# A change to a kernel

A Trainium2 kernel in raw Bass. Each change is traced through the code before it is run; then its result is given, and at the end why.

## The inputs

From the reference program:

~~~python
kernel_name = 'mk_gps_d2_gnn_r16_1be55d'
~~~

The reference program's inputs, by name, type and shape:

~~~text
x: float32 [625, 768]
src: int32 [10000]
dst: int32 [10000]
edge_type_8: int32 [10000]
L0_gnn_W1: float32 [8, 768, 768]
L0_gnn_root1: float32 [768, 768]
L0_gnn_b1: float32 [768]
L0_gnn_W2: float32 [8, 768, 768]
L0_gnn_root2: float32 [768, 768]
L0_gnn_b2: float32 [768]
L0_mix_W_qkv: float32 [768, 2304]
L0_mix_b_qkv: float32 [2304]
L0_mix_W_proj: float32 [768, 768]
L0_mix_b_proj: float32 [768]
L0_mix_random_features: float32 [256, 64]
L0_ffn_Wg: float32 [768, 8]
L0_ffn_bg: float32 [8]
L0_ffn_W1: float32 [8, 768, 192]
L0_ffn_b1: float32 [8, 192]
L0_ffn_W2: float32 [8, 192, 384]
L0_ffn_b2: float32 [8, 384]
L0_ffn_W3: float32 [8, 384, 768]
L0_ffn_b3: float32 [8, 768]
L1_gnn_W1: float32 [768, 1024]
L1_gnn_a_src1: float32 [4, 256]
L1_gnn_a_dst1: float32 [4, 256]
L1_gnn_b1: float32 [1024]
L1_gnn_g1: float32 [1024]
L1_gnn_be1: float32 [1024]
L1_gnn_Wr1: float32 [768, 1024]
L1_gnn_br1: float32 [1024]
L1_gnn_W2: float32 [1024, 768]
L1_gnn_a_src2: float32 [1, 768]
L1_gnn_a_dst2: float32 [1, 768]
L1_gnn_b2: float32 [768]
L1_gnn_g2: float32 [768]
L1_gnn_be2: float32 [768]
L1_gnn_Wr2: float32 [1024, 768]
L1_gnn_br2: float32 [768]
L1_mix_w_qkv: float32 [768, 2304]
L1_mix_w_proj: float32 [768, 768]
L1_mix_ln_in_g: float32 [768]
L1_mix_ln_in_b: float32 [768]
L1_mix_ln_out_g: float32 [768]
L1_mix_ln_out_b: float32 [768]
L1_ffn_router_w: float32 [768, 8]
L1_ffn_router_b: float32 [8]
L1_ffn_w1: float32 [8, 768, 1152]
L1_ffn_b1: float32 [8, 1152]
L1_ffn_w2: float32 [8, 1152, 768]
L1_ffn_b2: float32 [8, 768]
~~~

## The kernel

This version passes the check below. Parts that the changes do not touch are left out, as marked.

~~~python
from contextlib import ExitStack
import concourse.bass as bass
from concourse import mybir
F32 = mybir.dt.float32
F32R = mybir.dt.float32r
I32 = mybir.dt.int32
I16 = mybir.dt.int16
U16 = mybir.dt.uint16
U32 = mybir.dt.uint32
BF16 = mybir.dt.bfloat16
ALU = mybir.AluOpType
ACT = mybir.ActivationFunctionType
AX = mybir.AxisListType
ds = bass.ds
P = 128
# ... lines 16 to 21 left out
EDGES = 10000
EDGE_ROWS = 125
EDGE_COLS = EDGES // EDGE_ROWS
RELS = 8
DIM = 768
KD = DIM // P
# ... lines 28 to 33 left out
GROUPS = RELS * TILES
# ... lines 35 to 38 left out
SLOT = P
HOTS = 4
SLOTS = -(-((EDGES + GROUPS * (SLOT - 1)) // SLOT) // HOTS) * HOTS
assert HOTS % 2 == 0 and CHUNKS <= SLOTS
# ... lines 43 to 79 left out
        self.eng, self.sem, self.before, self.n = eng, sem, 0, 0
# ... lines 81 to 87 left out
        self.before, self.n = self.start + per * i, 0
    def leave(self, times):
        assert self.n == self.per, (self.n, self.per)
        self.before, self.n = self.start + self.per * times, 0
def build(nc, a, out):
    with ExitStack() as ctx:
# ... lines 94 to 97 left out
        def sem(name):
            return ctx.enter_context(nc.semaphore(name))
# ... lines 100 to 107 left out
        sorted_dram = dram("edges_sorted", (P * SLOTS, 1), I32)
        slot_rows_dram = dram("slot_rows", (XSLOTS * SLOT_ROWS, DIM), F32)
        slot_out_dram = [dram(f"slot_out{n}", (XSLOTS * SLOT_ROWS, DIM), F32) for n in range(2)]
# ... lines 111 to 113 left out
        X = keep("x_rows", [P, TILES, DIM], F32)
# ... lines 115 to 127 left out
        ident = keep("ident", [P, P], F32)
# ... lines 129 to 136 left out
        bias_rows = keep("bias_rows", [P, 2, DIM], F32)
        bias_row = [bias_rows[:, s, :] for s in range(2)]
        stage = [bias_rows[:, k // 2, k % 2 * WCOL:(k % 2 + 1) * WCOL] for k in range(STAGES)]
        ps = ctx.enter_context(nc.psum_tensor("banks", [P, 8, BANK], F32))
        graph = ExitStack()
        gr, _ = allocator(graph)
        srcl_f = gr("srcl_f", [P, SLOTS], F32)
        dst_f = gr("dst_f", [P, SLOTS], F32)
        dst_iota = gr("dst_iota", [P, COLS], I16)
        slot_group = gr("slot_group", [1, SLOTS], I32)
# ... lines 147 to 150 left out
        qk_bias = er("qk_bias", [P, 2 * KD], F32)
        sorted_sb = er("sorted_sb", [P, SLOTS], I32)
        part_i = er("part_i", [P, SLOTS], I32)
        zero_row = er("zero_row", [P, DIM], F32)
        pos_i = er("pos_i", [EDGE_ROWS, EDGE_COLS], I32)
        code_i = er("code_i", [EDGE_ROWS, EDGE_COLS], I32)
        with ExitStack() as here:
            srt, _ = allocator(here)
            XN = srt("xn_rows", [P, TILES, DIM], F32)
        with ExitStack() as here:
# ... lines 161 to 167 left out
            with ExitStack() as sorting:
                srt, _ = allocator(sorting)
                onehot_g = srt("onehot_g", [EDGE_ROWS, GROUPS, EDGE_COLS], F32)
                restart = srt("restart", [EDGE_ROWS, GROUPS, EDGE_COLS], F32)
                rank = srt("rank", [EDGE_ROWS, GROUPS, EDGE_COLS], F32)
                src_i = srt("src_i", [EDGE_ROWS, EDGE_COLS], I32)
                dst_i = srt("dst_i", [EDGE_ROWS, EDGE_COLS], I32)
                typ_i = srt("typ_i", [EDGE_ROWS, EDGE_COLS], I32)
                tile_i = srt("tile_i", [EDGE_ROWS, EDGE_COLS], I32)
                low_i = srt("low_i", [EDGE_ROWS, EDGE_COLS], I32)
                sub_i = srt("sub_i", [EDGE_ROWS, EDGE_COLS], I32)
                spot_i = srt("spot_i", [EDGE_ROWS, EDGE_COLS], I32)
                group_f = srt("group_f", [EDGE_ROWS, EDGE_COLS], F32)
                pos_f = srt("pos_f", [EDGE_ROWS, EDGE_COLS], F32)
# ... lines 182 to 194 left out
                group_of = srt("group_of", [EDGE_ROWS, 1], F32)
                fill_i = srt("fill_i", [P, SLOTS], I32)
# ... lines 197 to 210 left out
        ACC = rg("acc_rows", [P, TILES, DIM], F32)
# ... lines 212 to 225 left out
        XN1 = wide[:, :, 0:DIM]
        count = lt("count", [P, TILES, COLS], U16)
        absent = lt("absent", [P, TILES, COLS], BF16)
        with ExitStack() as here:
            ma, _ = allocator(here)
            Q, K, V = [ma(n, [P, TILES, DIM], F32) for n in ("q_rows", "k_rows", "v_rows")]
            XM = Q
            out_gain, out_shift, square = [ma(n, [P, DIM], F32) for n in ("out_gain", "out_shift", "square")]
# ... lines 234 to 256 left out
        with ExitStack() as here:
# ... lines 258 to 260 left out
            XL2 = [g22("xl2", [P, TILES, DIM])]
            a_row2 = [g2(f"a_row2_{k}", [P, DIM], F32) for k in range(2)]
            diag = [bias_row[0][:, 0:COLS], g_e[1]]
        late.close()
        with ExitStack() as here:
# ... lines 266 to 316 left out
            combT = scoresT
            gate_raw = fe("gate_raw", [P, KD, EXPERTS], F32)
            with ExitStack() as first:
                XE = allocator(first)[0]("xe_rows", [P, TILES, DIM], F32)
                out_b = allocator(first)[0]("out_b", [EXPERTS, DIM], F32)
            h_rows = fe("h_rows", [P, HID1], F32)
            slot_in = [fe(f"slot_in{s}", [P, DIM], F32) for s in range(2)]
            hT = fe2("hT", [P, HC1, P])
            y_rows = bias_row
            mixer_in = fe("mixer_in", [P, 2, DIM], F32)
            in_gain, in_shift = [mixer_in[:, k, :] for k in range(2)]
        raw_ready = sems("raw_ready", 2)
        hi_ready = sem("hi_ready")
        unit_ready = sem("unit_ready")
        unit_used = sem("unit_used")
        x_in, edges_in, rf_in = sem("x_in"), sem("edges_in"), sem("rf_in")
        bias_in = sem("bias_in")
        pad_zero, consts, masks = sem("pad_zero"), sem("consts"), sem("masks")
        vec_order = sem("vec_order")
        ln_var = sem("ln_var")
        ln_std = sem("ln_std")
        rows_ready = sem("rows_ready")
        tr_full = sem("tr_full")
        tr_hi = sem("tr_hi")
        tr_done = sem("tr_done")
# ... lines 342 to 354 stand in the diff
        C_full, C_hi, C_done = sem("mixC_full"), sem("mixC_hi"), sem("mixC_done")
        adj_zero = sem("adj_zero")
        dst_ready = sem("dst_ready")
        hot = sem("hot")
        apart_ready = sem("apart_ready")
        hot_b = sem("hot_b")
        slot_full = sem("slot_full")
        slot_done = sem("slot_done")
        a_ready = sem("a_ready")
        part_full, part_hi, part_lo = sem("part_full"), sem("part_hi"), sem("part_lo")
        back_hi = sem("back_hi")
        part_out = sems("part_out", STAGES)
        part_in = sems("part_in", BACKS)
        cnt_ready = sem("cnt_ready")
        agg_full, agg_used = sem("agg_full"), sem("agg_used")
        ends = {e: sem(f"{e}_end") for e in ("pe", "act", "vec")}
        gate_in = sem("gate_in")
        gate_split = sem("gate_split")
        gate_full = sem("gate_full")
        scoresT_ready = sem("scoresT_ready")
        gate_arg = sem("gate_arg")
        gate_exp = sem("gate_exp")
        comb_ready = sem("comb_ready")
        comb_full = sem("comb_full")
        combT_ready = sem("combT_ready")
# ... lines 380 to 433 left out
        U_SKIP = [U_XL[0] + GHEADS, U_XL[1] + DIM // GCOL]
        LAYERS = [[(KD, P, HID0), (HC0, HP0, HID0B), (HB0, P, DIM)], [(KD, P, HID1), (HC1, P, DIM)]]
# ... lines 436 to 474 left out
        RF_BANK, SORT_BANK, GROUP_BANK = 7, 1, 4
        assert SLOTS <= EDGE_ROWS
# ... lines 477 to 481 left out
        PR_FFN = [4 * SET, PR_SKIP[1] + DIM // GCOL * TILES]
# ... lines 483 to 489 left out
        GAT = [(GHEADS, 1, KD), (1, DIM // GCOL, GAT1 // P)]
        SKIPS = DIM // GCOL * TILES
# ... lines 492 to 502 left out
        def slots_beside(n):
            return range(n * SLOTS // CHUNKS, (n + 1) * SLOTS // CHUNKS)
# ... lines 505 to 508 left out
        def mm3(pe, dst, s, m, start, stop, after=None):
# ... lines 510 to 554 left out
        def _(sp):
            def load(u, src):
                if not (isinstance(u.n, int) and u.n < 2):
                    sp.wait_ge(unit_ready, u.n - 1)
                rows, k, n = src.shape
                dst = raw[u.slot][0:rows, 0:k * n].rearrange("p (k n) -> p k n", k=k)
                sp.dma_start(dst, src).then_inc(raw_ready[u.slot], 16)
            def store():
                for t in range(FULL):
                    sp.wait_ge(rows_done, t + 1)
                    sp.dma_start(out[t * P:(t + 1) * P, :], X[:, t, :]).then_inc(stored, 16)
                sp.wait_ge(rows_done, TILES)
                for rows in EVEN_ROWS:
                    sp.dma_start(out[FULL * P + rows.start:FULL * P + rows.stop, :], X[rows, FULL, :]).then_inc(stored, 16)
                sp.wait_ge(stored, 16 * (FULL + len(EVEN_ROWS)))
            for t, n in ((src_i, "src"), (dst_i, "dst"), (typ_i, "edge_type_8")):
                sp.dma_start(t[:, :], a[n].rearrange("(p c) -> p c", p=EDGE_ROWS)).then_inc(edges_in, 16)
            x = a["x"]
            sp.dma_start(X[:, 0:FULL, :], x[0:FULL * P, :].rearrange("(t p) d -> p t d", p=P)).then_inc(x_in, 16)
            sp.wait_ge(pad_zero, 1)
            for rows in EVEN_ROWS:
                sp.dma_start(X[rows, FULL, :], x[FULL * P + rows.start:FULL * P + rows.stop, :]).then_inc(x_in, 16)
            qkv = a["L0_mix_W_qkv"].rearrange("(k p) (s o) -> p k s o", p=P, s=3)
            for c in range(2):
                load(Unit(U_V + c), qkv[:, :, 2, wcols(c)])
# ... lines 580 to 587 stand in the diff
            def pair_load(first, name):
# ... lines 589 to 594 stand in the diff
            for h in range(2):
                relation_load(0, h)
            for h in range(HALVES):
                if h + 2 < HALVES:
                    relation_load(0, h + 2)
                if h == HALVES - 1:
                    for k in range(STAGES):
                        sp.wait_ge(part_out[k], 16 * len(range(k, TILES, STAGES)))
                    back_load(0)
                for t in range(TILES):
                    n = h * TILES + t
                    sp.wait_ge(part_hi, n + 1)
                    sp.dma_start(product_dram[h, :, t * WCOL:(t + 1) * WCOL], stage[n % STAGES]).then_inc(part_out[n % STAGES], 16)
            for k in range(STAGES):
                sp.wait_ge(part_out[k], 16 * len(range(k, BACKS * TILES, STAGES)))
            sp.wait_ge(part_full, CHUNKS)
            for h in range(1, BACKS):
                back_load(h)
            pair_load(U_ROOT2, "L0_gnn_root2")
            for k in range(STAGES):
                sp.wait_ge(part_out[k], 16 * (CHUNKS // STAGES))
            for h in range(BACKS, HALVES):
                sp.wait_ge(agg_full, TILES * (h - BACKS + 1))
                back_load(h)
            for h in range(HALVES):
                relation_load(1, h)
            sp.wait_ge(c_added, RELS - 1)
            sp.dma_start(count_dram, adj[:, 0:TILES, :].rearrange("p t c -> p (t c)")).then_inc(c_out, 16)
            def expert_loads(n, weights):
                placed_seen = False
                for u, (l, v, j) in enumerate(UNITS[n]):
                    rows, k, cols = unit_size(n, u)
                    s = u % RAWS
                    if v >= EXPERTS and not placed_seen:
                        sp.wait_ge(placed, 2 * (n + 1))
                        placed_seen = True
                    expert = v if v < EXPERTS else sp.value_load(slot_expert[0:1, v:v + 1], min_val=0, max_val=EXPERTS - 1)
                    sp.wait_ge(e_lo[n], u + 1)
                    sp.dma_start(RAW4[s][0:rows, 0:k * cols].rearrange("p (k n) -> p k n", k=k),
# ... lines 634 to 638 left out
            sp.wait_ge(e_lo[0], RAWS + SPLITS[0])
            with sp.Fori(0, 3) as i:
# ... lines 641 to 644 left out
            for layer in range(2):
                units = DIM // GCOL if layer else GHEADS
# ... lines 647 to 654 left out
        def _(pool):
# ... lines 656 to 660 left out
                hi, lo = at(W[s], slice(0, rows), slice(0, n))
                pool.tensor_tensor(hi, raw[s][0:rows, 0:n], zero_col[0:rows, :].broadcast_to([rows, n]), ALU.add).then_inc(hi_ready, 1)
                pool.wait_ge(hi_ready, u.n + 1)
                pool.tensor_tensor(lo, raw[s][0:rows, 0:n], f32(hi), ALU.subtract).then_inc(unit_ready, 1)
            def split_rest(first, times, per, n):
                with pool.Fori(0, times) as i:
                    for c in range(per):
                        split(Unit(first + c, i, per), n)
            pool.memset(X[:, FULL, :], 0.0).then_inc(pad_zero, 1)
            pool.memset(ident[:, :], 0.0).then_inc(consts, 1)
            pool.memset(eps_col[:, :], EPS).then_inc(consts, 1)
            pool.iota(iota_g[:, :], [[1, GROUPS]], base=0, channel_multiplier=0, allow_small_or_imprecise_dtypes=True).then_inc(consts, 1)
            pool.iota(iota_s[:, :], [[0, 1]], base=0, channel_multiplier=1, allow_small_or_imprecise_dtypes=True).then_inc(consts, 1)
            pool.memset(before[:, :], 0.0).then_inc(consts, 1)
            pool.memset(ones_f[:, :], 1.0).then_inc(consts, 1)
            pool.memset(f32(ones_r[:, :]), 1.0).then_inc(consts, 1)
            pool.memset(ones_g[:, :], 1.0).then_inc(consts, 1)
            pool.memset(fill_i[:, :], -1).then_inc(consts, 1)
            pool.memset(zero_col[:, :], 0.0).then_inc(consts, 1)
            pool.memset(restart[:, :, 1:EDGE_COLS], 1.0).then_inc(consts, 1)
            pool.memset(restart[:, :, 0:1], 0.0).then_inc(consts, 1)
            pool.iota(dst_iota[:, :], [[1, COLS]], base=0, channel_multiplier=0, allow_small_or_imprecise_dtypes=True).then_inc(consts, 1)
            pool.memset(zero_row[:, :], 0.0).then_inc(consts, 1)
            pool.wait_ge(consts, 14)
            pool.affine_select(out=ident[:, :], in_=ident[:, :], compare_op=ALU.not_equal, fill=1.0, base=0,
# ... lines 686 to 692 stand in the diff
                                        in_=code_i[:, c:c + 1], in_offset=None).then_inc(scattered, 16)
            split_rest(U_ROOT1, 1, 2, UNIT)
            after_phase(pool, 1)
            pool.memset(words(adj[:, GROUPS // 2:GROUPS, :]), 0).then_inc(adj_zero, 1)
            pool.wait_ge(unit_ready, U_ROOT2)
            split_rest(U_ROOT2, 1, 2, UNIT)
            split_rest(U_REL[1], RELS, 2, UNIT)
            def expert_rows(n):
                pool.memset(in_bias_f[:, :], 0.0).then_inc(consts, 1)
                pool.iota(iota_e[:, :], [[1, EXPERTS]], base=0, channel_multiplier=0, allow_small_or_imprecise_dtypes=True).then_inc(consts, 1)
                pool.iota(iota_m[:, :], [[1, MORE]], base=0, channel_multiplier=0, allow_small_or_imprecise_dtypes=True).then_inc(consts, 1)
                pool.memset(ones_e[:, :], 1.0).then_inc(consts, 1)
                pool.memset(restart_e[:, :, 1:CHOICES], 1.0).then_inc(consts, 1)
                pool.memset(restart_e[:, :, 0:1], 0.0).then_inc(consts, 1)
                pool.memset(before_e[:, :], 0.0).then_inc(consts, 1)
                pool.iota(iota_p[:, :], [[0, 1]], base=0, channel_multiplier=1, allow_small_or_imprecise_dtypes=True).then_inc(consts, 1)
                pool.memset(is_node[:, :], 0.0).then_inc(consts, 1)
                pool.iota(pad_place[:, :], [[-1, CHOSEN]], base=PAD_FROM + CHOSEN * LAST, channel_multiplier=-CHOSEN,
                          allow_small_or_imprecise_dtypes=True).then_inc(consts, 1)
                pool.wait_ge(consts, 14 + 10 * (n + 1))
                pool.affine_select(out=is_node[:, :], in_=is_node[:, :], compare_op=ALU.is_ge, fill=1.0, base=-LAST,
                                   pattern=[[0, 1]], channel_multiplier=1).then_inc(masks, 1)
                pool.affine_select(out=pad_place[:, :], in_=pad_place[:, :], compare_op=ALU.is_ge, fill=0.0, base=-LAST,
                                   pattern=[[0, CHOSEN]], channel_multiplier=1).then_inc(masks, 1)
                pool.affine_select(out=before_e[:, :], in_=before_e[:, :], compare_op=ALU.is_ge, fill=1.0, base=0,
# ... lines 718 to 749 left out
        def _(act):
            def std_of(n):
                act.activation(warm[:, n:n + 1], eps_col[:, :], ACT.Sqrt)
                act.wait_ge(ln_var, TILES * (n + 1))
                act.activation(std[:, :], mv[:, :, 1], ACT.Sqrt, bias=eps_col[:, :]).then_inc(ln_std, 1)
            def transposes_hi(start, kd=KD):
                for t in range(TILES):
                    tile_hi(start, t, kd)
            def tile_hi(start, t, kd=KD):
                for i, ks in enumerate(groups_of(kd)):
                    g = start + t * len(groups_of(kd)) + i
                    (into, k), n = chunk_of(ks[0]), len(ks)
                    act.wait_ge(tr_full, g + 1)
                    act.activation(into[0][:, k:k + n, t * P:(t + 1) * P], ps[:, tr_bank(g), 0:n * P].rearrange("p (k n) -> p k n", k=n),
                                   ACT.Copy).then_inc(tr_hi, 1)
            def unit_hi(n):
                u = Unit(n)
                act.wait_ge(raw_ready[u.slot], u.loads)
                if n >= 2:
                    act.wait_ge(unit_used, n - 1)
                act.activation(W[u.slot][0][:, 0:unit_cols(n)], raw[u.slot][:, 0:unit_cols(n)], ACT.Copy).then_inc(hi_ready, 1)
            def value_hi(j):
                col, t = j // TILES, j % TILES
                act.wait_ge(prod_used, PR_V0 + j + 1)
                act.activation(value_cols(col, t, 0), by_head(v_f[j % 2]), ACT.Copy).then_inc(v_hi, 1)
            for h in range(2):
# ... lines 776 to 785 stand in the diff
            transposes_hi(TR_0)
            unit_hi(U_V + 1)
            act.wait_ge(consts, 14)
            act.dma_start(slot_rows_dram.rearrange("(s p) d -> p s d", p=P), zero_row[:, :].unsqueeze(1).broadcast_to([P, XSLOTS, DIM])).then_inc(cleared, 16)
            for j in range(SET):
                value_hi(j)
                if j == TILES + 1:
                    unit_hi(U_MIX)
            def projection(n, j):
                act.wait_ge(A_full, 4 * j + 2 * n + 2)
                act.activation(halves((kT, qT)[n][0][:, :]), ps[:, (K_BANKS, Q_BANKS)[n], 0:HALF], ACT.Identity,
                               bias=qk_bias[:, (1 - n) * KD + j:(1 - n) * KD + j + 1]).then_inc(A_hi, 1)
            def key_features(j, n):
                t = KEY_TILES[n]
                act.wait_ge(B_full, 5 * j + n + 1)
                act.activation(phi_k[0][:, :, t, :].rearrange("p s t m -> p s (t m)"), ps[:, KEY_BANKS[n], 0:(t.stop - t.start) * FEATS],
                               ACT.Relu).then_inc(B_hi, 1)
            def query_features(j, g):
                half, m = g // 2, g % 2
# ... lines 805 to 810 stand in the diff
                    key_features(j, n)
                unit_hi(U_MIX + 2 * j + 2)
                projection(1, j)
                act.wait_ge(B_full, 5 * j + 4)
                act.activation(kvT_f, ps[:, O_BANKS.start, 0:2 * FEATS], ACT.Copy).then_inc(B_hi, 1)
                for g in range(2):
                    query_features(j, g)
                unit_hi(U_MIX + 2 * j + 3)
                query_features(j, 2)
                if j + 1 < PAIRS:
                    projection(0, j + 1)
                query_features(j, 3)
                act.wait_ge(C_full, 5 * j + 5)
                act.activation(halves(attnT[0][:, j, :]), ps[:, O_BANKS, 0:HALF], ACT.Copy, scale=MIX0_SCALE).then_inc(C_hi, 1)
            act.wait_ge(cleared, 16)
            end_phase(act, "act", 1)
            act.dma_start(bias_row[0][:, :], a["L0_gnn_b1"].partition_broadcast(P)).then_inc(bias_in, 16)
            act.dma_start(bias_row[1][:, :], a["L0_gnn_b2"].partition_broadcast(P)).then_inc(bias_in, 16)
            act.wait_ge(dst_ready, 1)
            def one_hot(s):
                k, i = s % HOTS, s // 2
                if i >= 2:
                    act.wait_ge(hot_b, i - 1)
                if s >= HOTS:
                    act.wait_ge(slot_full, s - HOTS + 1)
# ... lines 836 to 867 left out
            for n in range(CHUNKS):
                part_rows_hi(0, n)
                for s in slots_beside(n):
                    if s % 2 == 1 and s + HOTS < SLOTS:
# ... lines 872 to 876 left out
            act.wait_ge(slot_done, SLOTS)
# ... lines 878 to 1098 left out
        def _(vec):
            order = Order(vec, vec_order)
            def row_stats(src, t, width=DIM):
# ... lines 1102 to 1105 left out
            def normalise(n, src, dst, ready=True, width=DIM, gain=None, shift=None, counted=False):
# ... lines 1107 to 1163 left out
            every = [EDGE_ROWS, GROUPS, EDGE_COLS]
            vec.wait_ge(edges_in, 48)
# ... lines 1166 to 1179 left out
            vec.wait_ge(rf_hi, 1)
            vec.tensor_tensor(rfT[1][:, :], ps[:, RF_BANK, 0:FEATS], f32(rfT[0][:, :]), ALU.subtract).then_inc(rf_lo, 1)
# ... lines 1182 to 1191 left out
            vec.tensor_copy(in_row[:, :], rank[:, :, EDGE_COLS - 1]).then_inc(sort_row, 1)
# ... lines 1193 to 1206 left out
                        value_lo(j - 1)
                value_lo(last - 1)
            vec.wait_ge(bias_in, 32)
            values(0, 3)
            vec.wait_ge(sort_sum, 2)
            order.step(vec.tensor_scalar(need_i[:, :], ps[0:EDGE_ROWS, SORT_BANK, GROUPS:2 * GROUPS], float(SLOT - 1), None, ALU.add))
            order.wait()
            order.step(vec.tensor_scalar(need_s[:, :], need_i[:, :], SLOT.bit_length() - 1, None, ALU.arith_shift_right))
            order.wait()
            order.step(vec.tensor_copy(need_f[:, :], need_s[:, :]))
            order.wait()
            order.step(vec.tensor_tensor_scan(slot_end[:, :], ones_g[:, :], need_f[:, :], 0.0, ALU.mult, ALU.add))
            order.wait()
            order.step(vec.tensor_tensor(slot_base[:, :], slot_end[:, :], need_f[:, :], ALU.subtract))
            order.step(vec.tensor_scalar(past[:, :], slot_end[:, :], iota_s[:, :], None, ALU.is_le))
            order.wait()
            order.step(vec.scalar_tensor_tensor(offset_g[:, :], slot_base[:, :], float(SLOT), ps[0:EDGE_ROWS, SORT_BANK, 0:GROUPS], ALU.mult, ALU.add))
            vec.tensor_reduce(group_of[:, :], past[:, :], AX.X, ALU.add).then_inc(group_ready, 1)
            order.wait()
            order.step(vec.scalar_tensor_tensor(rank[:, :, :], rank[:, :, :], -1.0, offset_g[:, :].unsqueeze(2).broadcast_to(every), ALU.add, ALU.add))
            values(3, 6)
            order.wait()
            order.step(vec.tensor_tensor(rank[:, :, :], rank[:, :, :], onehot_g[:, :, :], ALU.mult))
            values(6, 8)
# ... lines 1231 to 1237 stand in the diff
                t = (kT, qT)[n]
                vec.wait_ge(A_hi, 2 * j + n + 1)
                vec.scalar_tensor_tensor(halves(t[1][:, :]), ps[:, (K_BANKS, Q_BANKS)[n], 0:HALF], qk_bias[:, (1 - n) * KD + j:(1 - n) * KD + j + 1],
                                         halves(f32(t[0][:, :])), ALU.add, ALU.subtract).then_inc(A_done, 1)
            def key_features(j, n):
                t = KEY_TILES[n]
                hi, lo = [part[:, :, t, :].rearrange("p s t m -> p s (t m)") for part in phi_k]
                vec.wait_ge(B_hi, 4 * j + n + 1)
                vec.scalar_tensor_tensor(lo, ps[:, KEY_BANKS[n], 0:(t.stop - t.start) * FEATS], 0.0, f32(hi), ALU.max, ALU.subtract).then_inc(B_done, 1)
            def query_features(j, g):
                half, m = g // 2, g % 2
                hi, lo = at(phi_qT, slice(None), m, slice(None), cols_half(half))
                vec.wait_ge(C_hi, 5 * j + g + 1)
                vec.scalar_tensor_tensor(lo, ps[:, QUERY_BANKS[m], 0:HALF], 0.0, f32(hi), ALU.max, ALU.subtract).then_inc(C_done, 1)
            def keys_values(j):
                of_hi, of_lo = kv_parts(O_BANKS.start + 1)
                part = kv_part.rearrange("p (s m d) -> p s m d", s=2, m=2)
                vec.wait_ge(B_full, 5 * j + 5)
                order.step(vec.tensor_copy(part, of_lo))
                order.wait()
                order.step(vec.tensor_tensor(part, of_hi, part, ALU.add))
                order.wait()
# ... lines 1260 to 1265 stand in the diff
            order.wait()
            order.step(vec.tensor_scalar(low_i[:, :], spot_i[:, :], P - 1, None, ALU.bitwise_and))
            order.step(vec.tensor_scalar(sub_i[:, :], spot_i[:, :], 7, None, ALU.arith_shift_right))
# ... lines 1269 to 1275 stand in the diff
                for n in range(3):
                    key_features(j, n)
                unit_lo(U_MIX + 2 * j + 2)
                projection(1, j)
                for g in range(2):
                    query_features(j, g)
                keys_values(j)
                unit_lo(U_MIX + 2 * j + 3)
                query_features(j, 2)
                if j + 1 < PAIRS:
                    projection(0, j + 1)
                query_features(j, 3)
                hi, lo = [halves(t[:, j, :]) for t in attnT]
# ... lines 1289 to 1295 stand in the diff
            order.step(vec.tensor_scalar(sorted_sb[:, :], sorted_sb[:, :], 1023, None, ALU.bitwise_and))
            order.wait()
            vec.tensor_copy(dst_f[:, :], sorted_sb[:, :]).then_inc(dst_ready, 1)
            order.wait()
            vec.wait_ge(dst_ready, 1)
            add_products(PR_PROJ, X)
            end_phase(vec, "vec", 1)
            def one_hot(s):
                k = s % HOTS
                ins = vec.tensor_scalar(src_hot[k][:, :], dst_iota[:, 0:P], srcl_f[:, s:s + 1], None, ALU.is_equal)
                if s % 2 == 0:
                    ins = vec.tensor_scalar(dst_hot[k][:, :], dst_iota[:, :], dst_f[:, s:s + 1], None, ALU.is_equal)
                ins.then_inc(hot, 1)
            def add_slot(s):
                g = vec.value_load(slot_group[0:1, s:s + 1], min_val=0, max_val=GROUPS - 1)
                if s > 0:
                    vec.wait_ge(slot_done, s)
                block_of = adj[:, ds(g, 1), :].rearrange("p g (h c) -> p (g h) c", h=2)
                vec.wait_ge(slot_full, s + 1)
                vec.tensor_tensor(block_of, block_of, ps[:, 2 * (s % 2):2 * (s % 2) + 2, 0:HALF], ALU.add).then_inc(slot_done, 1)
            def split_lo(u):
                vec.wait_ge(hi_ready, u.n + 1)
                vec.tensor_tensor(W[u.slot][1][:, :], raw[u.slot][:, :], f32(W[u.slot][0][:, :]), ALU.subtract).then_inc(unit_ready, 1)
            def part_rows_lo(n):
                h, t = n // TILES, n % TILES
# ... lines 1321 to 1363 left out
            for n in range(CHUNKS):
                for s in slots_beside(n):
                    add_slot(s)
                    if s + HOTS < SLOTS:
# ... lines 1368 to 1615 left out
            for t in range(TILES):
                own = csum[:, t, t * P:(t + 1) * P]
                vec.tensor_tensor(own, own, ident[:, :], ALU.add).then_inc(c_ready, 1)
# ... lines 1619 to 1656 left out
            def gat(layer):
# ... lines 1658 to 1679 left out
                def diagonal(h):
# ... lines 1681 to 1690 left out
                    for t in range(TILES):
                        vec.tensor_scalar(diag[layer][:, t * P:(t + 1) * P], ident[:, :], alpha[0][h % 2][:, t:t + 1], None, ALU.mult).then_inc(diag_ready, 1)
# ... lines 1693 to 1732 left out
                def output_row(t):
                    row = wide[:, t, 0:DIM].rearrange("p (c n) -> p c n", c=2)
# ... lines 1735 to 1738 left out
                def norm_row(t):
                    vec.wait_ge(o_used, seen + t + 1)
                    row_stats(wide, t, DIM)
# ... lines 1742 to 1745 left out
                    order.step(vec.scalar_tensor_tensor(wide[:, t, 0:DIM], wide[:, t, 0:DIM], mv[:, t, 0:1], bias_row[1][:, :], ALU.subtract, ALU.mult))
                def add_row(t):
# ... lines 1748 to 1751 left out
                    order.step(vec.scalar_tensor_tensor(X[:, t, :], wide[:, t, 0:DIM], rstd[:, t:t + 1], X[:, t, :], ALU.mult, ALU.add))
# ... lines 1753 to 1841 left out
        def _(pe):
            def transposes(start, src, ready=None, kd=KD):
                g = start
                for t in range(TILES):
                    if ready is not None:
                        pe.wait_ge(rows_ready, ready + t + 1)
                    for ks in groups_of(kd):
                        if g >= 8:
                            pe.wait_ge(tr_done, g - 7)
                        for k in ks:
                            ins = pe.transpose(ps[:, g % 8, (k - ks[0]) * P:(k - ks[0] + 1) * P], src[:, t, k * P:(k + 1) * P], ident[:, :])
                        ins.then_inc(tr_full, 1)
                        g += 1
                return g
            def products(start, first, act_of, kd=KD, units=2, cols=WCOL):
                g = start
                for c in range(units):
                    pe.wait_ge(unit_ready, first + c + 1)
                    w = unit_view((first + c) % 2, kd, cols)
                    for t in range(TILES):
                        if g >= 8:
                            pe.wait_ge(prod_used, g - 7)
                        for k in range(kd):
                            act_t, m = act_of(k)
                            ins = mm3(pe, ps[:, g % 8, 0:cols], at(act_t, slice(None), m, slice(t * P, (t + 1) * P)), at(w, slice(None), k),
                                      k == 0, k == kd - 1, unit_used if c > 0 and t == 0 and k == 0 else None)
                        ins.then_inc(prod_full, 1)
                        g += 1
                used()
# ... lines 1871 to 1880 stand in the diff
                pe.wait_ge(unit_ready, U_V + c + 1)
                w = unit_view((U_V + c) % 2, KD, WCOL)
                for t in tiles:
                    j = c * TILES + t
                    pe.wait_ge(tr_done, TR_0 + max(2 * (t + 1), v_bank(j) + 1 + (8 if v_bank(j) < 2 else 0)))
                    if j >= 8:
                        pe.wait_ge(prod_used, PR_V0 + j - 7)
                    for k in range(KD):
                        act_t, m = chunk_of(k)
                        ins = mm3(pe, ps[:, v_bank(j), 0:WCOL], at(act_t, slice(None), m, slice(t * P, (t + 1) * P)), at(w, slice(None), k), k == 0, k == KD - 1)
                    ins.then_inc(prod_full, 1)
            values(range(EARLY), 0)
            pe.wait_ge(sort_row, 1)
            pe.wait_ge(consts, 12)
            pe.wait_ge(tr_done, TR_0 + SET)
            pe.matmul(ps[0:EDGE_ROWS, SORT_BANK, 0:GROUPS], before[0:EDGE_ROWS, 0:EDGE_ROWS], in_row[:, :], start=True, stop=True).then_inc(sort_sum, 1)
            pe.matmul(ps[0:EDGE_ROWS, SORT_BANK, GROUPS:2 * GROUPS], ones_f[0:EDGE_ROWS, 0:EDGE_ROWS], in_row[:, :], start=True, stop=True).then_inc(sort_sum, 1)
            values(range(EARLY, TILES), 0)
            used()
            values(range(2), 1)
            pe.wait_ge(group_ready, 1)
            values(range(2, TILES), 1)
            used()
            def projection(n, j, half):
# ... lines 1905 to 1918 left out
                return ins
            def key_features(j, n, unit_done=False):
                tiles = KEY_TILES[n]
                for t in range(tiles.start, tiles.stop):
                    i = t - tiles.start
                    ins = heads3(KEY_BANKS[n], slice(i * FEATS, (i + 1) * FEATS), at(kT, slice(None), slice(t * P, (t + 1) * P)), rfT,
                                 unit_done and i == 0)
                ins.then_inc(B_full, 1)
            def query_features(j, g, unit_done=False):
                half, m = g // 2, g % 2
                heads3(QUERY_BANKS[m], slice(0, HALF), at(rfT, slice(None), slice(m * P, (m + 1) * P)), at(qT, slice(None), cols_half(half)),
                       unit_done).then_inc(C_full, 1)
            def keys_values(j):
                for s in range(2):
                    for t in range(TILES):
                        rows_of = slice(0, LAST if t == FULL else P)
                        for h in range(2):
                            ins = pe.matmul(ps[:, O_BANKS.start, s * FEATS:(s + 1) * FEATS], attnT[s][rows_of, j, t * P:(t + 1) * P],
                                            phi_k[h][rows_of, s, t, :], start=(t == 0 and h == 0), stop=(t == FULL and h == 1))
                            if s == 0 and t == 0 and h == 0:
                                ins.then_inc(unit_used, 1)
                ins.then_inc(B_full, 1)
            def attention(j, half):
                for s in range(2):
                    for m in range(2):
# ... lines 1944 to 1950 stand in the diff
            for j in range(PAIRS):
                pe.wait_ge(A_done, 2 * j + 1)
                if j > 0:
                    pe.wait_ge(C_done, 5 * (j - 1) + 3)
                key_features(j, 0, j == 0)
                key_features(j, 1)
                if j > 0:
                    pe.wait_ge(C_done, 5 * (j - 1) + 4)
                else:
                    pe.wait_ge(prod_used, PR_V0 + SET)
                projection(1, j, 0)
                pe.wait_ge(B_done, 4 * j + 1)
                key_features(j, 2)
                projection(1, j, 1)
                if j == 0:
                    pe.wait_ge(v_lo, SET)
                else:
                    pe.wait_ge(C_done, 5 * j)
                pe.wait_ge(B_done, 4 * j + 3)
                keys_values(j)
                pe.wait_ge(A_done, 2 * j + 2)
                query_features(j, 0)
                query_features(j, 1)
                pe.wait_ge(B_hi, 4 * j + 4)
                for g in range(4):
                    ins = pe.transpose(ps[:, O_BANKS.start + 1, g * P:(g + 1) * P], kvT_f[:, g * P:(g + 1) * P], ident[:, :])
# ... lines 1977 to 2045 left out
            pe.wait_ge(slot_done, SLOTS)
# ... lines 2047 to 2058 left out
            def experts(n):
# ... lines 2060 to 2067 left out
                for t in range(TILES):
                    ins = pe.transpose(ps[:, 2, t * EXPERTS:(t + 1) * EXPERTS], scoresT[:, t * P:(t + 1) * P], ident[0:EXPERTS, 0:EXPERTS])
# ... lines 2070 to 2080 left out
                for t in range(TILES):
                    ins = pe.transpose(ps[0:EXPERTS, 5 + t // 4, (t % 4) * P:(t % 4 + 1) * P], comb[:, t, :], ident[:, :])
# ... lines 2083 to 2092 left out
                group_of, full_of, bank_until = {}, {}, {}
# ... lines 2094 to 2098 left out
                def transposes_of(l, v):
# ... lines 2100 to 2105 left out
                    for bank, ks in zip(T_BANKS[n][l], t_chunks(n, l)):
                        if bank in bank_until:
                            pe.wait_ge(t_lo[n], bank_until[bank])
                        for i, k in enumerate(ks):
                            src = slot_in[v % 2][:, k * rows:(k + 1) * rows] if l == 0 else h_rows[:, h_cols(n, l - 1, slice(k * rows, (k + 1) * rows))]
                            ins = pe.transpose(ps[0:rows, bank, i * P:(i + 1) * P], src, ident[:, :])
# ... lines 2112 to 2116 left out
                    group_of[l, v] = groups
                def layer(l, v):
# ... lines 2119 to 2129 left out
                    for j in range(parts(n, l)):
# ... lines 2131 to 2133 left out
                        if j == 0:
                            pe.wait_ge(t_lo[n], group_of[l, v])
# ... lines 2136 to 2168 left out
            def rows_products(tr, src, ready, start, first):
                def transposes_of(t):
                    pe.wait_ge(rows_ready, ready + t + 1)
                    for i, ks in enumerate(groups_of(KD)):
# ... lines 2173 to 2176 left out
                        for k in ks:
                            ins = pe.transpose(ps[:, tr_bank(g), (k - ks[0]) * P:(k - ks[0] + 1) * P], src[:, t, k * P:(k + 1) * P], ident[:, :])
# ... lines 2179 to 2202 left out
            for d in range(TILES):
                if d >= 2:
                    pe.wait_ge(c_done, d - 1)
                for t in range(TILES):
                    ins = pe.transpose(ps[:, 4 + 2 * (d % 2) + t // FULL, (t % FULL) * P:(t % FULL + 1) * P], csum[:, t, d * P:(d + 1) * P], ident[:, :])
# ... lines 2208 to 2219 left out
            def gat(layer):
# ... lines 2221 to 2246 left out
                def weights_t(g):
# ... lines 2248 to 2250 left out
                    for t in range(TILES):
                        ins = pe.transpose(ps[:, 4 + t // FULL, (t % FULL) * P:(t % FULL + 1) * P], g_p[g % 2][:, t * P:(t + 1) * P], ident[:, :])
# ... lines 2253 to 2321 left out
_INPUTS = ['x', 'src', 'dst', 'edge_type_8', 'L0_gnn_W1', 'L0_gnn_root1', 'L0_gnn_b1', 'L0_gnn_W2', 'L0_gnn_root2', 'L0_gnn_b2',
           'L0_mix_W_qkv', 'L0_mix_b_qkv', 'L0_mix_W_proj', 'L0_mix_b_proj', 'L0_mix_random_features',
# ... lines 2324 to 2328 left out
def kernel(**inputs):
# ... lines 2330 to 2337 left out
    result = nc.dram_tensor("rows_out", (NODES, DIM), F32, kind="ExternalOutput").ap()
# ... lines 2339 to 2341 left out
~~~

## The check

Each version is built for the chip and then run in the instruction-level simulator with its race detector on. The run must end, and the outputs must be finite and agree with the reference within bounds. A version can fail by a data race, a semaphore race, a deadlock, NaN or inf, wrong values, a read of memory that it has not written, or a refusal by the build. The simulator fills memory that was never written with NaN and refuses most reads of bytes that still belong to an earlier tile.

## Change 1, to the kernel above

~~~diff
--- before.py
+++ after.py
@@ -342,13 +342,12 @@
         prod_full = sem("prod_full")
         prod_used = sem("prod_used")
         sort_row = sem("sort_row")
-        group_ready, group_full, rf_lo = sem("group_ready"), sem("group_full"), sem("rf_lo")
+        group_ready, rf_lo = sem("group_ready"), sem("rf_lo")
         sort_sum = sem("sort_sum")
         pos_ready = sem("pos_ready")
         filled = sem("filled")
         scattered = sem("scattered")
-        sorted_in = sem("sorted_in")
-        rf_full, rf_hi = sem("rf_full"), sem("rf_hi")
+        early_full, rf_hi = sem("early_full"), sem("rf_hi")
         A_full, A_hi, A_done = sem("mixA_full"), sem("mixA_hi"), sem("mixA_done")
         B_full, B_hi, B_done = sem("mixB_full"), sem("mixB_hi"), sem("mixB_done")
         v_hi, v_lo = sem("v_hi"), sem("v_lo")
@@ -580,8 +579,6 @@
             for j in range(PAIRS):
                 for c in range(2):
                     load(Unit(U_MIX + 2 * j + c), qkv[:, :, 1 - c, j * P:(j + 1) * P])
-            sp.wait_ge(scattered, 16 * EDGE_COLS)
-            sp.dma_start(sorted_sb[:, :], sorted_dram.rearrange("(p c) o -> p (c o)", p=P)).then_inc(sorted_in, 16)
             def relation_load(layer, h):
                 w = a[("L0_gnn_W1", "L0_gnn_W2")[layer]].rearrange("r (k p) o -> r p k o", p=P)
                 load(Unit(U_REL[layer] + h), w[h // 2, :, :, wcols(h % 2)])
@@ -589,6 +586,8 @@
                 for c in range(2):
                     load(Unit(first + c), chunks(a[name])[:, :, wcols(c)])
             pair_load(U_PROJ, "L0_mix_W_proj")
+            sp.wait_ge(scattered, 16 * EDGE_COLS)
+            sp.dma_start(sorted_sb[:, :], sorted_dram.rearrange("(p c) o -> p (c o)", p=P)).then_inc(edges_in, 16)
             pair_load(U_ROOT1, "L0_gnn_root1")
             def back_load(h):
                 sp.dma_start(back_rows[h % BACKS][:, :, :].rearrange("p t n -> p (t n)"), product_dram[h]).then_inc(part_in[h % BACKS], 16)
@@ -686,7 +685,7 @@
                                pattern=[[-1, P]], channel_multiplier=1).then_inc(masks, 1)
             pool.affine_select(out=before[:, :], in_=before[:, :], compare_op=ALU.is_ge, fill=1.0, base=0,
                                pattern=[[-1, P]], channel_multiplier=1).then_inc(masks, 1)
-            pool.wait_ge(filled, 16)
+            pool.wait_ge(filled, 32)
             pool.wait_ge(pos_ready, 1)
             for c in range(EDGE_COLS):
                 pool.indirect_dma_start(out=sorted_dram, out_offset=bass.IndirectOffsetOnAxis(ap=pos_i[:, c:c + 1], axis=0),
@@ -776,10 +775,10 @@
                 act.dma_start(rf2[:, :, h * HEAD0:(h + 1) * HEAD0], a["L0_mix_random_features"].rearrange("(c p) d -> p c d", p=P)).then_inc(rf_in, 16)
             act.dma_start(bias_row[0][:, :], a["L0_mix_b_qkv"][2 * DIM:3 * DIM].partition_broadcast(P)).then_inc(bias_in, 16)
             act.dma_start(bias_row[1][:, :], a["L0_mix_b_proj"].partition_broadcast(P)).then_inc(bias_in, 16)
-            act.dma_start(qk_bias[:, :], a["L0_mix_b_qkv"][0:2 * DIM].rearrange("(j p) -> p j", p=P), allow_slow_non_contiguous=True).then_inc(rf_in, 16)
+            act.dma_start(qk_bias[:, :], a["L0_mix_b_qkv"][0:2 * DIM].rearrange("(j p) -> p j", p=P), allow_slow_non_contiguous=True).then_inc(filled, 16)
             act.wait_ge(consts, 9)
             act.dma_start(sorted_dram.rearrange("(p c) o -> p (c o)", p=P), fill_i[:, :]).then_inc(filled, 16)
-            act.wait_ge(rf_full, 1)
+            act.wait_ge(early_full, 1)
             act.activation(rfT[0][:, :], ps[:, RF_BANK, 0:FEATS], ACT.Copy).then_inc(rf_hi, 1)
             std_of(0)
             unit_hi(U_V)
@@ -805,6 +804,7 @@
                 act.wait_ge(C_full, 5 * j + g + 1)
                 act.activation(phi_qT[0][:, m, :, cols_half(half)], ps[:, QUERY_BANKS[m], 0:HALF], ACT.Relu).then_inc(C_hi, 1)
             unit_hi(U_MIX + 1)
+            act.wait_ge(filled, 32)
             projection(0, 0)
             for j in range(PAIRS):
                 for n in range(3):
@@ -1231,7 +1231,7 @@
             unit_lo(U_MIX)
             values(8, SET)
             order.wait()
-            vec.wait_ge(group_full, 1)
+            vec.wait_ge(early_full, 2)
             order.step(vec.tensor_scalar(slot_group[:, :], ps[0:1, GROUP_BANK, 0:SLOTS], float(GROUPS - 1), None, ALU.min))
             order.step(vec.tensor_reduce(pos_f[:, :], rank[:, :, :].rearrange("p g c -> p c g"), AX.X, ALU.add))
             def projection(n, j):
@@ -1260,6 +1260,7 @@
                 order.step(vec.tensor_copy(kv_own(kv[0]), part))
                 order.wait()
                 vec.tensor_tensor(kv_own(kv[1]), part, kv_own(f32(kv[0][:, :])), ALU.subtract).then_inc(B_done, 1)
+            vec.wait_ge(filled, 32)
             projection(0, 0)
             order.wait()
             order.step(vec.tensor_copy(spot_i[:, :], pos_f[:, :]))
@@ -1269,7 +1270,6 @@
             order.wait()
             vec.scalar_tensor_tensor(pos_i[:, :], low_i[:, :], float(SLOTS), sub_i[:, :], ALU.mult, ALU.add).then_inc(pos_ready, 1)
             unit_lo(U_MIX + 1)
-            vec.wait_ge(filled, 16)
             for part in kv:
                 order.step(vec.memset(f32(part[:, :]), 0.0))
             for j in range(PAIRS):
@@ -1289,7 +1289,7 @@
                 vec.wait_ge(C_hi, 5 * j + 5)
                 vec.scalar_tensor_tensor(lo, ps[:, O_BANKS, 0:HALF], MIX0_SCALE, f32(hi), ALU.mult, ALU.subtract).then_inc(C_done, 1)
             add_bias(X, bias_row[1])
-            vec.wait_ge(sorted_in, 16)
+            vec.wait_ge(edges_in, 64)
             order.step(vec.tensor_scalar(part_i[:, :], sorted_sb[:, :], 10, None, ALU.arith_shift_right))
             order.wait()
             order.step(vec.tensor_copy(srcl_f[:, :], part_i[:, :]))
@@ -1871,10 +1871,10 @@
             def used(n=1):
                 pe.drain().then_inc(unit_used, n)
             pe.wait_ge(masks, 2)
-            pe.wait_ge(rf_in, 48)
+            pe.wait_ge(rf_in, 32)
             for c in range(2):
                 ins = pe.transpose(ps[:, RF_BANK, c * P:(c + 1) * P], rf2[:, c, :], ident[:, :])
-            ins.then_inc(rf_full, 1)
+            ins.then_inc(early_full, 1)
             pe.wait_ge(rf_lo, 1)
             transposes(TR_0, XN, ROWS_0)
             def values(tiles, c):
@@ -1944,7 +1944,7 @@
                         ins = mm3(pe, ps[:, O_BANKS.start + half, 0:HALF], at(kv, slice(None), kv_block(s, m)),
                                   at(phi_qT, slice(None), m, s, cols_half(half)), s == 0 and m == 0, s == 1 and m == 1)
                 return ins
-            pe.transpose(ps[0:1, GROUP_BANK, 0:SLOTS], group_of[0:SLOTS, :], ident[0:SLOTS, 0:SLOTS]).then_inc(group_full, 1)
+            pe.transpose(ps[0:1, GROUP_BANK, 0:SLOTS], group_of[0:SLOTS, :], ident[0:SLOTS, 0:SLOTS]).then_inc(early_full, 1)
             pe.wait_ge(prod_used, PR_V0 + 8)
             for half in range(2):
                 projection(0, 0, half)
~~~

### Trace

1. Hunks in order.
   - Semaphore list: `group_full` and `rf_full` become `early_full`; `sorted_in` is dropped.
   - SP: the `scattered` wait and the `sorted_sb` load move from before `pair_load(U_PROJ, ...)` to after it, and the load now increments `edges_in`.
   - Pool: the `filled` wait before the scatters goes from 16 to 32.
   - Act: the `qk_bias` load increments `filled` instead of `rf_in`; the `RF_BANK` copy waits `early_full` 1.
   - Act: a `filled` 32 wait is added before `projection(0, 0)`.
   - Vec: the `GROUP_BANK` read waits `early_full` 2.
   - Vec: a `filled` 32 wait is added before `projection(0, 0)`, and the `filled` 16 wait before the `kv` memsets is removed.
   - Vec: the `sorted_sb` read waits `edges_in` 64.
   - PE: the `rf_in` wait goes from 48 to 32; both transposes increment `early_full`.
   No buffer, shape or bank changes.

2. `early_full`. The first increment is on the second `RF_BANK` transpose: `ins.then_inc(early_full, 1)`, value 1. The second is on the `group_of` transpose, value 2. Could the second increment satisfy act's wait for 1 in place of the first? Between them PE has `pe.wait_ge(rf_lo, 1)`. `rf_lo` comes from vec after `vec.wait_ge(rf_hi, 1)`, and `rf_hi` comes from the act copy that follows `act.wait_ge(early_full, 1)`. So the second increment cannot occur until act's wait has passed. The Trainium skill's tensor engine page also states that matmuls complete in program order, and a transpose is a matmul there, so one increment on the second RF transpose covers both.

3. Vec's wait for 2 needs both increments, and the maximum is 2. The group transpose still follows `pe.wait_ge(group_ready, 1)`. Vec increments `group_ready` with the `tensor_reduce` into `group_of`, before `values(3, 6)` and before its own wait, so vec does not block its producer. The merged name covers the same producing instruction as `group_full` did, and the read of `ps[0:1, GROUP_BANK, 0:SLOTS]` stays behind it.

4. `rf_in`. The loop `for h in range(2)` issues two `rf2` loads at 16 each: 32. The third contributor, `qk_bias`, has left. PE's `pe.wait_ge(rf_in, 32)` therefore needs both loads in full. With the old 48 it would hang; with 32 it does not. The DMA page says only the full count proves that all data landed, and 32 is the full total of two transfers, so partial counts from the two cannot satisfy it.

5. `filled`. The contributors are `qk_bias` at 16 and the `sorted_dram` fill at 16, both on act's queue, total 32. That page warns that completion is not FIFO per issuing engine and that two in-flight DMAs can mix their counts. Is there a wait at 16 left that the wrong DMA, or a mixture, could meet? The printed waits are pool 32, act 32 and vec 32; the 16 waits at pool and vec are both gone. Each remaining wait demands all of both transfers.

6. Does waiting for 32 create a cycle? The fill needs `act.wait_ge(consts, 9)`. Pool increments `consts` by its memsets and iotas, of which `fill_i` is the ninth, before its `filled` wait; it also passes `pool.wait_ge(consts, 14)` on its own work. Both DMAs are issued before act's `early_full` wait. Nothing here depends on vec or the PE beyond what act had already passed. Pool's scatters then start after the -1 fill has landed, so the order of fill and scatter in DRAM is kept.

7. `qk_bias` readers. The old PE wait of 48 covered the bias for act and vec transitively. Who covers it now? Act's first reader is `projection(0, 0)`, with `bias=qk_bias[...]`, directly preceded by `act.wait_ge(filled, 32)`. Vec's first reader is its own `projection(0, 0)`, directly preceded by `vec.wait_ge(filled, 32)`. Later projections (`projection(1, j)` for j=0, up to the last pair) follow on the same queues. PE's projection prints no `qk_bias` argument; its body is left out, but the bias is applied by act and vec. The buffer comes from `er`, ahead of the scoped allocations, so the later landing does not by itself overlap a scoped tenant.

8. The removed vec wait. It stood before `vec.memset(f32(part[:, :]), 0.0)` over `kv`; `kv` may reuse the bytes of `fill_i`, which the fill DMA reads. Is the memset now unprotected? The new wait for 32 is earlier in the same stream, before `projection(0, 0)`, and includes the fill in full. Every vec instruction that was behind the old wait remains behind the new one.

9. Does moving that wait earlier block pool? Vec waits `filled` 32 and then makes `pos_ready`; pool waits `filled` 32 and then `pos_ready`. The fill depends on neither, per step 6. No cycle. `order.wait()` follows the projection as before, so `pos_f` is complete before `spot_i` is copied from it.

10. `edges_in`. Three loads give 48; the `sorted_sb` load makes it 64. Can the fourth load help meet `vec.wait_ge(edges_in, 48)` while a source load is still in flight? SP first waits `scattered` at 16 * 80 = 1280. All 80 scatters follow `pool.wait_ge(pos_ready, 1)`, and `pos_ready` is incremented by vec's `pos_i` instruction, far after vec's 48 wait. So the fourth increment follows that wait. The wait for 64 is the sum of all four, and SP's `sorted_sb` load reads DRAM only after all scatters are complete.

11. The move in SP order. `pair_load(U_PROJ)` loads units U_PROJ and U_PROJ+1, which wait `unit_ready` U_PROJ-1 and U_PROJ. Must vec reach the sorted read to supply these? Vec's pair loop calls `unit_lo(U_MIX + 2 * j + 2)` and `+ 3`. For j=0 these are U_MIX+2 and U_MIX+3; for a middle j=2, +6 and +7; for the last pair, U_MIX+2*PAIRS and the next, which are U_PROJ and U_PROJ+1 since the mix loads run 2*PAIRS units. All lie before `vec.wait_ge(edges_in, 64)`. So SP can issue both PROJ loads, then the sorted load, and vec then gets its 64. `pair_load(U_ROOT1)` still comes after the scatter wait.

12. PROJ loads can now start before the scatters end. Do they overwrite scatter operands? They write `raw[u.slot]`, already used by U_V and U_MIX loads during the sort, while `pos_i` and `code_i` are separate `er` tensors. Phase reuse of those follows `end_phase(vec, "vec", 1)`, and vec passes `edges_in` 64 before it, so the scatters are complete by then. `sorted_sb` is likewise read only after 64. ROOT1's ordering behind `scattered` is unchanged, so pool's split of that pair meets the same dependencies.

13. Left-out lines may hold other uses of the retired names or of `edges_in` and `rf_in`; no printed line shows one. The riskiest access is the read of `qk_bias` after it left `rf_in`, closed by `act.wait_ge(filled, 32)` and `vec.wait_ge(filled, 32)`. Next is the shared `edges_in`, closed by the chain `edges_in` 48, `pos_ready`, `scattered`. No fault stands, so a pass is expected.

Verdict before the run: it passes the check (chance of passing: 93 in 100).

### Result

The version passed the check.

## Why change 1 passed

A near version failed with a semaphore race:

~~~text
SemaphoreRace: Pool (I-1897) waits for semaphore $127 filled >= 16, which can be met by Activation (I-2431) (incremented it to 16) and also by Activation (I-2433) (incremented it to 32): on hardware the wait may pass after either.
~~~

From that version to this one (the hunks that bear on the fault; 7 others are left out):

~~~diff
--- before.py
+++ after.py
@@ -687,5 +686,5 @@
             pool.affine_select(out=before[:, :], in_=before[:, :], compare_op=ALU.is_ge, fill=1.0, base=0,
                                pattern=[[-1, P]], channel_multiplier=1).then_inc(masks, 1)
-            pool.wait_ge(filled, 16)
+            pool.wait_ge(filled, 32)
             pool.wait_ge(pos_ready, 1)
             for c in range(EDGE_COLS):
~~~

The place most easily broken is `filled`, because the change puts a second DMA on it: act's `qk_bias` load and act's fill of `sorted_dram`, 16 each. Pool must not scatter into `sorted_dram` before the fill has landed. The line that makes Pool's own wait prove this is `pool.wait_ge(filled, 32)`: 32 is the sum of both transfers, so no subset meets it.

The near version kept `pool.wait_ge(filled, 16)` with both loads on `filled`. The message names the pool wait and two Activation increments, to 16 and to 32; these are likely the `qk_bias` load and the fill, in issue order. The deciding rule comes from the message (a wait is a race when an increment that it did not count can also meet it, ordered neither after the wait nor after the increments that it counted). The Trainium skill's DMA page agrees: completion is not FIFO per issuing engine, and two DMAs in flight on one semaphore can mix their counts. On a chip that wait alone could pass while the fill is still writing; whether `pool.wait_ge(pos_ready, 1)` would still have held the scatter back in the near version depends on hunks that are not printed (not run).

The other mergers hold by order. The fourth `edges_in` increment follows `scattered`, hence `pos_ready`, hence vec's wait for 48. The second `early_full` increment follows `rf_lo`, hence act's wait for 1. In the kernel before the change, `filled` had one contributor, so 16 was its whole total.

The trace in hindsight. The forecast was right. Step 5 decided it: two transfers of 16 on `filled`, and every printed wait at 32; the near version's failure is exactly the wait at 16 that it looked for. Steps 2 and 10 closed the other two merged semaphores by dependency chains, and the result agrees. Step 11 takes `U_PROJ` to follow the `U_MIX` units, though the definitions are left out; step 7 leaves PE's projection body unseen, and step 12 relies on separate `er` allocations and the unseen `end_phase`. The pass settles these for the simulator only.

To carry over. When a change merges semaphores that count DMAs, check that every wait needs the full total of transfers that may be in flight, or is passed before the next increment can be issued, or counts only increments that the next one is ordered after.
